# A change to a kernel

A Trainium2 kernel in Tile for eight cores. Each change is traced through the code before it is run; then its result is given, and at the end why.

## The inputs

From the reference program:

~~~python
kernel_name = 'mk_hybrid_d1_jaxref_r8_a6402f'
~~~

The reference program's inputs, by name, type and shape, before any split over the cores:

~~~text
L0_attn_a_x: bfloat16 [16, 512, 128]
L0_attn_a_w_in: bfloat16 [384, 128]
L0_attn_a_b_in: bfloat16 [384]
L0_attn_a_w_out: bfloat16 [128, 128]
L0_attn_a_b_out: bfloat16 [128]
L0_attn_b_Wqkv: bfloat16 [384, 128]
L0_attn_b_Wo: bfloat16 [128, 128]
L0_attn_b_log_xi: bfloat16 [16]
L0_attn_b_pi_gate_logit: bfloat16 [16]
L0_attn_b_e_gate_logit: bfloat16 [16]
L0_ffn_gate_w: bfloat16 [16, 128]
L0_ffn_Wg: bfloat16 [16, 256, 128]
L0_ffn_Wu: bfloat16 [16, 256, 128]
L0_ffn_Wd: bfloat16 [16, 128, 256]
L0_ffn_Ws_g: bfloat16 [256, 128]
L0_ffn_Ws_u: bfloat16 [256, 128]
L0_ffn_Ws_d: bfloat16 [128, 256]
~~~

## The kernel

This version passes the check below.

~~~python
import math
import numpy as np
import concourse.bass as bass
import concourse.tile as tile
from concourse import mybir
F32 = mybir.dt.float32
BF = mybir.dt.bfloat16
HF = mybir.dt.float16
I32 = mybir.dt.int32
AF = mybir.ActivationFunctionType
OP = mybir.AluOpType
AX = mybir.AxisListType
NB = 2
H = 16
RS8 = 1.0 / math.sqrt(8.0)
NEG = -30000.0
BOUND = 60.0
MAGIC = 12582912.0
def input_shard_spec():
    return {"L0_attn_a_x": (("core_a", "core_b", "hbm"), None, None)}
def _consts():
    p = np.arange(128)
    ident = np.eye(128, dtype=np.float32)
    tri = (p[:, None] <= p[None, :]).astype(np.float32)
    ones = np.ones((128, 128), np.float32)
    mk = np.where(p[:, None] > p[None, :], NEG, 0.0).astype(np.float32)
    q64 = np.arange(64)
    mka = np.where((p[:, None] % 64) > q64[None, :], NEG, 0.0)
    mqa = np.where(q64[None, :] > (p[:, None] % 64), NEG, 0.0)
    iota1 = np.broadcast_to((np.arange(64) + 1.0)[None, :], (128, 64))
    ind = np.zeros((128, 512), np.float32)
    ind[0, 0::4] = 1.0
    cb = np.concatenate([ident, tri, ones, mk, mk.T, mka, mqa, iota1, ind], axis=1)
    tok = (np.arange(4)[None, :] * 128 + p[:, None]).astype(np.float32)
    kfrac = np.arange(0, 8, 2, dtype=np.float32) / np.float32(8)
    invf = (np.float32(math.pi) ** (np.float32(1.0) - kfrac)).astype(np.float32)
    th1 = (tok[:, :, None] * invf[None, None, :]).astype(np.float32)
    posc = tok - 256.0
    cf = np.concatenate([ident, th1.reshape(128, 16), posc, np.full((128, 4), -0.5, np.float32), ones], axis=1)
    return cb.astype(np.float16), cf.astype(np.float32)
def kernel(tc, ins, outs):
    nc = tc.nc
    V, A, G, T, S = nc.vector, nc.scalar, nc.gpsimd, nc.tensor, nc.sync
    out = outs[0]
    cb_np, cf_np = _consts()
    cb_d = nc.inline_tensor(cb_np, name="cbf")
    cf_d = nc.inline_tensor(cf_np, name="cfp")
    from contextlib import ExitStack
    es = ExitStack()
    with es:
        cp = es.enter_context(tc.tile_pool(name="cp", bufs=1))
        wp = es.enter_context(tc.tile_pool(name="wp", bufs=2))
        pp = es.enter_context(tc.tile_pool(name="pp", bufs=2, space=bass.MemoryType.PSUM))
        turn = {"n": 0, "alone": False}
        def wtag():
            turn["n"] ^= 1
            return "W1" if turn["alone"] or turn["n"] else "W0"
        def PW(bank=None):
            return pp.tile([128, 512], F32, name="pw", tag=wtag() if bank is None else f"W{bank}", bufs=1)
        def PWB(bank=None):
            return pp.tile([128, 1024], HF, name="pwb", tag=wtag() if bank is None else f"W{bank}", bufs=1)
        def PSB():
            return pp.tile([128, 2048], HF, name="psb", tag="S", bufs=3)
        def both(g0, g1, lead):
            for _ in range(lead):
                next(g0)
                yield
            live = [g0, g1]
            while live:
                for g in list(live):
                    try:
                        next(g)
                        yield
                    except StopIteration:
                        live.remove(g)
        def PS2():
            return pp.tile([128, 2, 512], F32, name="ps2", tag="S", bufs=3)
        def after(inst, dep):
            cls = mybir.DependencyClass.NoSync if inst.ins.engine == dep.ins.engine else mybir.DependencyClass.Sync
            tc.add_manual_dep(inst.ins, dep.ins.name, mybir.DependencyInfo(cls, mybir.DependencyReason.DATA),
                              reason="order")
            return inst
        mark = {}
        PX = ins["L0_attn_a_x"]
        xs_all = cp.tile([128, NB, 128], BF, name="xs")
        S.dma_start(out=xs_all[:], in_=PX[:, :, :].rearrange("b (p r) d -> p b r d", r=4)[:, :, 0, :])
        xs = [xs_all[:, b:b + 1, :] for b in range(NB)]
        winT = cp.tile([128, 1, 384], BF, name="winT")
        S.dma_start_transpose(out=winT[:], in_=ins["L0_attn_a_w_in"][:, :])
        xsT = cp.tile([128, 1, NB * 128], BF, name="xsT")
        S.dma_start_transpose(out=xsT[:], in_=PX[:, :, :].rearrange("b (p r) d -> (b p) r d", r=4)[:, 0, :])
        cf = cp.tile([128, cf_np.shape[1]], F32, name="cf")
        S.dma_start(out=cf[:], in_=cf_d[:, :])
        binb = cp.tile([128, 384], BF, name="binb")
        S.dma_start(out=binb[:], in_=ins["L0_attn_a_b_in"][:].unsqueeze(0).to_broadcast([128, 384]))
        cb = cp.tile([128, cb_np.shape[1]], HF, name="cb")
        S.dma_start(out=cb[:], in_=cb_d[:, :])
        gv = cp.tile([128, 3, 16], BF, name="gv")
        for i, nm in enumerate(["L0_attn_b_pi_gate_logit", "L0_attn_b_e_gate_logit", "L0_attn_b_log_xi"]):
            S.dma_start(out=gv[:, i, :], in_=ins[nm][:].unsqueeze(0).to_broadcast([128, 16]))
        woaT = cp.tile([128, 1, 128], BF, name="woaT")
        S.dma_start_transpose(out=woaT[:], in_=ins["L0_attn_a_w_out"][:, :])
        bout = cp.tile([1, 128], BF, name="bout")
        S.dma_start(out=bout[:], in_=ins["L0_attn_a_b_out"][:].unsqueeze(0))
        xb_all = cp.tile([128, NB, 4, 128], BF, name="xb")
        S.dma_start(out=xb_all[:], in_=PX[:, :, :].rearrange("b (j p) d -> p b j d", p=128))
        xb = [xb_all[:, b] for b in range(NB)]
        gwT = cp.tile([128, 1, 16], BF, name="gwT")
        S.dma_start_transpose(out=gwT[:], in_=ins["L0_ffn_gate_w"][:, :])
        wqkvT = cp.tile([128, 1, 384], BF, name="wqkvT")
        S.dma_start_transpose(out=wqkvT[:], in_=ins["L0_attn_b_Wqkv"][:, :])
        wobT = cp.tile([128, 1, 128], BF, name="wobT")
        S.dma_start_transpose(out=wobT[:], in_=ins["L0_attn_b_Wo"][:, :])
        wsg = cp.tile([128, 1, 256], BF, name="wsg")
        S.dma_start_transpose(out=wsg[:], in_=ins["L0_ffn_Ws_g"][:, :])
        wsu = cp.tile([128, 1, 256], BF, name="wsu")
        S.dma_start_transpose(out=wsu[:], in_=ins["L0_ffn_Ws_u"][:, :])
        wsd = cp.tile([128, 2, 128], BF, name="wsd")
        S.dma_start_transpose(out=wsd[:], in_=ins["L0_ffn_Ws_d"][:, :])
        wgT = cp.tile([128, 1, 4096], BF, name="wgT")
        S.dma_start_transpose(out=wgT[:], in_=ins["L0_ffn_Wg"][:, :, :].rearrange("e f d -> (e f) d"))
        wuT = cp.tile([128, 1, 4096], BF, name="wuT")
        S.dma_start_transpose(out=wuT[:], in_=ins["L0_ffn_Wu"][:, :, :].rearrange("e f d -> (e f) d"))
        wdT = cp.tile([128, 2, 2048], BF, name="wdT")
        S.dma_start_transpose(out=wdT[:], in_=ins["L0_ffn_Wd"][:, :, :].rearrange("e d f -> (e d) f"))
        o = 0
        def take(w):
            nonlocal o
            r = cb[:, o:o + w]
            o += w
            return r
        ident = take(128)
        tri = take(128)
        ones = take(128)
        mk_kq = take(128)
        mk_qk = take(128)
        mka = take(64)
        mqa = take(64)
        iota1 = take(64).rearrange("p (s t) -> p s t", t=2).unsqueeze(1).to_broadcast([128, 16, 32, 2])
        ind = take(512)
        identf = cf[:, 0:128]
        th1 = cf[:, 128:144].rearrange("p (j f) -> p j f", f=4)
        posc = cf[:, 144:148]
        mhalf = cp.tile([128, 4], F32, name="mhalf")
        G.memset(mhalf[:], -0.5)
        onesf = cf[:, 152:280]
        zeros = cp.tile([1, 288], HF, name="zeros")
        G.memset(zeros[:], 0.0)
        QK, VA = [], []
        for b in range(NB):
            t = cp.tile([128, 4, 2, 16, 32], HF, name=f"QK{b}")
            QK.append(t)
            v = cp.tile([128, 4, 16, 9], HF, name=f"VA{b}")
            VA.append(v)
        onesb = cp.tile([128, 128], BF, name="onesb")
        V.memset(onesb[:], 1.0)
        pws = PW()
        T.matmul(pws[:, 0:384], onesb[:], winT[:, 0, :], start=True, stop=True)
        wsum = cp.tile([128, 384], F32, name="wsum")
        A.copy(wsum[:], pws[:, 0:384])
        def ln_stats(x):
            st = wp.tile([128, 4, 6], F32, name="st")
            mv = wp.tile([128, 4, 2], F32, name="mv")
            for j in range(4):
                V.bn_stats(st[:, j, :], x[:, j, :])
            for j in range(4):
                V.bn_aggr(mv[:, j, :], st[:, j, :])
            ve = wp.tile([128, 4], F32, name="ve")
            V.tensor_scalar(ve[:], mv[:, :, 1], 1e-5, None, op0=OP.add)
            rs = wp.tile([128, 4], F32, name="rs")
            G.tensor_tensor(rs[:], ve[:], mhalf[:], op=OP.pow)
            return mv, rs
        def ln_apply(x, mv, rs, dst, act=(), dep=None):
            if act:
                nm = wp.tile([128, 4], F32, name="lnm")
                V.scalar_tensor_tensor(nm[:], mv[:, :, 0], -1.0, rs[:], op0=OP.mult, op1=OP.mult)
            for j in range(4):
                if j in act:
                    A.activation(out=dst[:, j, :], in_=x[:, j, :], func=AF.Identity, scale=rs[:, j:j + 1],
                                 bias=nm[:, j:j + 1])
                else:
                    inst = V.tensor_scalar(dst[:, j, :], x[:, j, :], mv[:, j, 0:1], rs[:, j:j + 1],
                                           op0=OP.subtract, op1=OP.mult)
                    if dep is not None:
                        after(inst, dep)
        xbb = {}
        def row_stats(x):
            st = wp.tile([128, 6], F32, name="sta")
            V.bn_stats(st[:], x[:, 0, :])
            mv = wp.tile([128, 2], F32, name="mva")
            V.bn_aggr(mv[:], st[:])
            ve = wp.tile([128, 1], F32, name="vea")
            V.tensor_scalar(ve[:], mv[:, 1:2], 1e-5, None, op0=OP.add)
            rs = wp.tile([128, 1], F32, name="rsa")
            G.tensor_tensor(rs[:], ve[:], mhalf[:, 0:1], op=OP.pow)
            nmean = wp.tile([128, 1], F32, name="nma")
            V.tensor_scalar(nmean[:], mv[:, 0:1], -1.0, None, op0=OP.mult)
            return nmean, rs
        def attn_a(b):
            pq = PW()
            T.matmul(pq[:, 0:384], xsT[:, 0, 128 * b:128 * b + 128], winT[:, 0, :], start=True, stop=True)
            nmean, rs = row_stats(xs[b])
            yield
            qkv = wp.tile([128, 48, 8], F32, name="qkva")
            qkvf = qkv[:].rearrange("p h d -> p (h d)")
            V.scalar_tensor_tensor(qkvf, wsum[:], nmean[:], pq[:, 0:384], op0=OP.mult, op1=OP.add)
            V.scalar_tensor_tensor(qkvf, qkvf, rs[:], binb[:], op0=OP.mult, op1=OP.add)
            qk = wp.tile([128, 32, 32], HF, name="qka")
            V.memset(qk[:].rearrange("p h r -> p (h r)"), 0.0)
            G.memset(qk[:, 16:32, 24:25], 1.0)
            V.tensor_copy(qk[:, :, 0:8], qkv[:, 0:32, :])
            V.tensor_tensor(qk[:, 0:16, 8:16], qkv[:, 0:16, :], qk[:, 0:16, 0:8], op=OP.subtract)
            V.tensor_tensor(qk[:, 16:32, 16:24], qkv[:, 16:32, :], qk[:, 16:32, 0:8], op=OP.subtract)
            G.tensor_copy(qk[:, 0:16, 16:24], qk[:, 0:16, 0:8])
            G.tensor_copy(qk[:, 16:32, 8:16], qk[:, 16:32, 0:8])
            va = wp.tile([128, 16, 17], HF, name="vaa")
            G.memset(va[:, :, 16:17], 1.0)
            V.tensor_copy(va[:, :, 0:8], qkv[:, 32:48, :])
            V.tensor_tensor(va[:, :, 8:16], qkv[:, 32:48, :], va[:, :, 0:8], op=OP.subtract)
            yield
            ptq = PWB()
            for g in range(8):
                T.transpose(ptq[:, 128 * g:128 * g + 128], qk[:, 4 * g:4 * g + 4, :], ident)
            qkT = wp.tile([128, 8, 128], HF, name="qkaT")
            mark["qkT"] = V.tensor_copy(qkT[:], ptq[:].rearrange("p (a b) -> p a b", b=128))
            def QT(h, sg_):
                return qkT[32 * (h % 4):32 * (h % 4) + 24, h // 4, 64 * sg_:64 * sg_ + 64]
            def KT(h, sg_):
                return qkT[32 * (h % 4):32 * (h % 4) + 24, 4 + h // 4, 64 * sg_:64 * sg_ + 64]
            mx = wp.tile([128, 4, 4], F32, name="mxa")
            for t2 in range(2):
                yield
                s1 = PS2()
                s1v = s1[:, :, 0:256].rearrange("p a (g k) -> p a g k", k=64)
                for g in range(4):
                    for a in range(2):
                        h = 4 * g + 2 * t2 + a
                        for sg_ in range(2):
                            T.matmul(s1v[64 * sg_:64 * sg_ + 64, a, g, :], QT(h, sg_), KT(h, sg_), start=(g == 0),
                                     stop=False, skip_group_check=True)
                for a in range(2):
                    T.matmul(s1v[:, a], ident, mqa.unsqueeze(1).to_broadcast([128, 4, 64]), start=False, stop=True,
                             skip_group_check=True)
                V.tensor_reduce(out=mx[:, 2 * t2:2 * t2 + 2, :], in_=s1v, axis=AX.X, op=OP.max)
            V.tensor_scalar(qk[:, 0:16, 24].rearrange("p (g a) -> p a g", a=4), mx[:], -1.0, None, op0=OP.mult)
            yield
            ptq2 = PWB()
            for g in range(4):
                T.transpose(ptq2[:, 128 * g:128 * g + 128], qk[:, 4 * g:4 * g + 4, :], ident)
            qT2 = wp.tile([128, 4, 128], HF, name="qaT2")
            V.tensor_copy(qT2[:], ptq2[:, 0:512].rearrange("p (a b) -> p a b", b=128))
            pT = wp.tile([128, 4, 4, 64], HF, name="pTa")
            for t2 in range(2):
                yield
                s2 = PS2()
                s2v = s2[:, :, 0:256].rearrange("p a (g k) -> p a g k", k=64)
                for g in range(4):
                    for a in range(2):
                        r0 = 32 * (2 * t2 + a)
                        for sg_ in range(2):
                            sl = slice(64 * sg_, 64 * sg_ + 64)
                            T.matmul(s2v[sl, a, g, :], qkT[r0:r0 + 25, 4 + g, sl], qT2[r0:r0 + 25, g, sl],
                                     start=(g == 0), stop=False, skip_group_check=True)
                for a in range(2):
                    T.matmul(s2v[:, a], ident, mka.unsqueeze(1).to_broadcast([128, 4, 64]), start=False, stop=True,
                             skip_group_check=True)
                mark["pTa"] = A.activation(out=pT[:, 2 * t2:2 * t2 + 2], in_=s2v, func=AF.Exp, scale=RS8)
            yield
            po = PW()
            pov = po[:, 0:272].rearrange("p (h d) -> p h d", d=17)
            for h in range(H):
                for sg_ in range(2):
                    sl = slice(64 * sg_, 64 * sg_ + 64)
                    T.matmul(pov[sl, h, :], pT[sl, h % 4, h // 4, :], va[sl, h, :], start=True, stop=True,
                             skip_group_check=True)
            rc = wp.tile([128, 16], F32, name="rca")
            mark["pv"] = V.reciprocal(rc[:], pov[:, :, 16])
            ol = wp.tile([128, 16, 8], F32, name="ola")
            V.tensor_copy(ol[:], pov[:, :, 8:16])
            on = wp.tile([128, 16, 8], F32, name="ona")
            V.tensor_tensor(on[:], pov[:, :, 0:8], ol[:], op=OP.add)
            V.tensor_tensor(on[:], on[:], rc[:].unsqueeze(2).to_broadcast([128, 16, 8]), op=OP.mult)
            if b == 0:
                pbo = PW()
                after(T.matmul(pbo[:, 0:128], ind[0:1, 0:128], bout[:], start=True, stop=True), mark["pTa"])
                bo = cp.tile([128, 128], F32, name="bo")
                A.copy(bo[:], pbo[:, 0:128])
                for i in range(NB):
                    xbb[i] = wp.tile([128, 4, 128], F32, name="xbb", tag=f"xf0_{i}", bufs=1)
                    G.tensor_tensor(xbb[i][:], xb[i], bo[:].unsqueeze(1).to_broadcast([128, 4, 128]), op=OP.add)
            yield
            pot = PW()
            T.transpose(pot[:, 0:128], on[:].rearrange("p h d -> p (h d)"), identf)
            oT = wp.tile([128, 2, 128, 4], HF, name="oTa")
            V.memset(oT[:].rearrange("p a s r -> p (a s r)"), 0.0)
            V.tensor_copy(oT[:, 0, :, 0], pot[:, 0:128])
            V.tensor_tensor(oT[:, 1, :, 0], pot[:, 0:128], oT[:, 0, :, 0], op=OP.subtract)
            oTf = oT[:].rearrange("p a s r -> p a (s r)")
            pr = PW()
            for j in range(4):
                js = slice(128 * j, 128 * j + 128)
                T.matmul(pr[:, js], oTf[:, 0, js], woaT[:, 0, :], start=True, stop=False)
                T.matmul(pr[:, js], oTf[:, 1, js], woaT[:, 0, :], start=False, stop=True)
            y = wp.tile([128, 4, 128], F32, name="x1", tag=f"x1_{b}", bufs=1)
            V.tensor_tensor(y[:], pr[:].rearrange("p (j d) -> p j d", d=128), xbb[b][:], op=OP.add)
            x1[b] = y
        def head_tiles():
            hd = {"sc": wp.tile([128, 2, 4, 16], F32, name="sc", bufs=1),
                  "scb": wp.tile([128, 2, 4, 16], HF, name="scb", bufs=1)}
            for b in range(NB):
                hd["hb", b] = wp.tile([128, 4, 128], HF, name="hb")
                hd["hT", b] = wp.tile([128, 512], HF, name="hT")
            return hd
        def head(b, x, hd, busy=False):
            pt = PW()
            for j in range(4):
                T.transpose(pt[:, 128 * j:128 * j + 128], x[:, j, :], identf)
            xT32 = wp.tile([128, 512], F32, name="xT32", tag="qka")
            (V.tensor_copy if busy else A.copy)(xT32[:], pt[:])
            mv, rs = ln_stats(x)
            yield "stats"
            ln_apply(x, mv, rs, hd["hb", b], act=(2, 3))
            pl = PW()
            lg = pl[:, 0:64].rearrange("p (j e) -> p j e", e=16)
            for j in range(4):
                T.matmul(lg[:, j, :], xT32[:, 128 * j:128 * j + 128], gwc[:], start=True, stop=True,
                         skip_group_check=True)
            yield
            mx = wp.tile([128, 4], F32, name="mxg")
            V.tensor_reduce(out=mx[:], in_=lg, axis=AX.X, op=OP.max)
            lm = wp.tile([128, 4, 16], F32, name="lm")
            V.tensor_tensor(lm[:], lg, mx[:].unsqueeze(2).to_broadcast([128, 4, 16]), op=OP.subtract)
            V.tensor_tensor(lm[:], lm[:], rs[:, 0:4].unsqueeze(2).to_broadcast([128, 4, 16]), op=OP.mult)
            ex = wp.tile([128, 4, 16], F32, name="ex")
            hd["exi"] = A.activation(out=ex[:], in_=lm[:], func=AF.Exp)
            yield "sums"
            sm = wp.tile([128, 4], F32, name="smg")
            V.tensor_reduce(out=sm[:], in_=ex[:], axis=AX.X, op=OP.add)
            rc = wp.tile([128, 4], F32, name="rcg")
            V.reciprocal(rc[:], sm[:])
            sl = slice(2 * b, 2 * b + 2)
            V.tensor_tensor(hd["sc"][:, :, sl, :], ex[:].rearrange("p (q r) e -> p r q e", r=2),
                            rc[:].rearrange("p (q r) -> p r q", r=2).unsqueeze(3).to_broadcast([128, 2, 2, 16]),
                            op=OP.mult)
            mark["soft"] = G.tensor_copy(hd["scb"][:, :, sl, :], hd["sc"][:, :, sl, :])
            pth = PWB()
            for j in range(4):
                T.transpose(pth[:, 128 * j:128 * j + 128], hd["hb", b][:, j, :], ident)
            V.tensor_copy(hd["hT", b][:], pth[:, 0:512])
        def ffn(xin, li, hd, ys=None):
            x16, hs, xg, wsl, selT, sel, eo = [{} for _ in range(7)]
            hT = [hd["hT", b] for b in range(NB)]
            hb = [hd["hb", b] for b in range(NB)]
            sc, scb, exi = hd["sc"], hd["scb"], hd["exi"]
            if li == 1:
                for b in range(NB):
                    x16[b] = wp.tile([128, 4, 128], HF, name="x16")
                    after(G.tensor_copy(x16[b][:], xin[b][:]), mark["soft"])
            ps = PW()
            for par in range(2):
                sct = T.transpose(ps[0:64, 128 * par:128 * par + 128], sc[:, par].rearrange("p a e -> p (a e)"), identf)
            scT = wp.tile([64, 256], F32, name="scT", bufs=1)
            V.tensor_copy(scT[:], ps[0:64, 0:256])
            top = wp.tile([64, 64], F32, name="top", bufs=1)
            wk = wp.tile([64, 256], F32, name="wk", bufs=1)
            def shared(b, f):
                gu = PS2()
                after(T.matmul(gu[:, 0, :], wsg[:, 0, 128 * f:128 * f + 128], hT[b][:], start=True, stop=True), sct)
                T.matmul(gu[:, 1, :], wsu[:, 0, 128 * f:128 * f + 128], hT[b][:], start=True, stop=True)
                gl = wp.tile([128, 2, 512], HF, name="gls", tag="oTa")
                after(A.activation(out=gl[:, 0, :], in_=gu[:, 0, :], func=AF.Gelu), exi)
                A.copy(gl[:, 1, :], gu[:, 1, :])
                if f == 0:
                    hs[b] = wp.tile([128, 2, 512], HF, name="hs")
                G.tensor_tensor(hs[b][:, f, :], gl[:, 0, :], gl[:, 1, :], op=OP.mult)
            cur = scT
            for r in range(8):
                V.max(top[:, 8 * r:8 * r + 8], cur[:])
                if r < 7:
                    V.match_replace(wk[:], top[:, 8 * r:8 * r + 8], cur[:], -1e30)
                    cur = wk
                if r % 2 == 0:
                    shared(r // 4, (r // 2) % 2)
                yield
            tsw = wp.tile([64, 64], F32, name="tsw", bufs=1)
            V.stream_shuffle(tsw[:], top[:], [(i + 16) % 32 for i in range(32)])
            tm = wp.tile([64, 64], F32, name="tm", bufs=1)
            V.tensor_tensor(tm[:], top[:], tsw[:, ::-1], op=OP.max)
            thr = wp.tile([64, 1], F32, name="thr")
            V.tensor_reduce(out=thr[:], in_=tm[:], axis=AX.X, op=OP.min)
            msk = wp.tile([64, 256], HF, name="msk", bufs=1)
            V.tensor_scalar(msk[:], scT[:], thr[:], None, op0=OP.is_ge)
            yield
            pm = PWB()
            for par in range(2):
                T.transpose(pm[:, 64 * par:64 * par + 64], msk[:, 128 * par:128 * par + 128], ident[0:64, 0:64])
            mt = wp.tile([128, 4, 2, 16], HF, name="mt")
            V.tensor_copy(mt[:].rearrange("p q r e -> p r q e"),
                          pm[:, 0:128].rearrange("p (r q e) -> p r q e", r=2, e=16))
            mtv = mt[:].rearrange("p (b a) r e -> p b (a r) e", b=2)
            pc = PW()
            pos = pc[:, 0:128].rearrange("p (b j e) -> p b j e", b=2, e=16)
            for i in range(3):
                T.matmul(pos[:, :, i + 1:4, :], ones, mtv[:, :, i:i + 1, :].to_broadcast([128, 2, 3 - i, 16]),
                         start=(i == 0), stop=False, skip_group_check=True)
            T.matmul(pc[:, 0:128], tri, mt[:].rearrange("p q r e -> p (q r e)"), start=False, stop=True,
                     skip_group_check=True)
            pmk = wp.tile([128, 8, 16, 2], HF, name="pmk", bufs=1)
            V.tensor_tensor(pmk[:], pc[:, 0:128].rearrange("p (j e) -> p j e", e=16).unsqueeze(3)
                            .to_broadcast([128, 8, 16, 2]),
                            mt[:].rearrange("p q r e -> p (q r) e").unsqueeze(3).to_broadcast([128, 8, 16, 2]),
                            op=OP.mult)
            yield
            po2 = {0: None, 1: None}
            if li == 1:
                pot = PS2()
                for b in range(NB):
                    po2[b] = pot[:, b, :]
                    open_out(po2[b], li, x16[b], hs[b])
            for b in range(NB):
                sel[b] = wp.tile([128, 4, 16, 64], HF, name="sel")
                selT[b] = wp.tile([128, 8, 512], HF, name="selT")
                for j in range(4):
                    V.tensor_tensor(sel[b][:, j].rearrange("p e (s t) -> p e s t", t=2), iota1,
                                      pmk[:, 4 * b + j].unsqueeze(2).to_broadcast([128, 16, 32, 2]), op=OP.is_equal)
                    S.dma_start_transpose(out=selT[b][:, :, 128 * j:128 * j + 128],
                                          in_=sel[b][:, j].rearrange("p e s -> p (e s)"))
                    yield
            mark["selT"] = selT
            def gather(b):
                sf = sel[b][:].rearrange("p j e s -> p j (e s)")
                xg[b] = wp.tile([128, 16, 64], HF, name="xg")
                pg2 = PS2()
                for n in range(2):
                    pg = pg2[:, n, :]
                    for j in range(4):
                        T.matmul(pg, hb[b][:, j, :], sf[:, j, 512 * n:512 * n + 512], start=(j == 0), stop=(j == 3))
                    A.copy(xg[b][:, 8 * n:8 * n + 8, :].rearrange("p e s -> p (e s)"), pg)
                    yield
                pwt = PW()
                wv = pwt[:, 0:16].rearrange("p (q e) -> p q e", e=2)
                for q in range(8):
                    for j in range(4):
                        T.matmul(wv[:, q, :], sf[:, j, 128 * q:128 * q + 128],
                                 scb[:, j % 2, 2 * b + j // 2, 2 * q:2 * q + 2], start=(j == 0), stop=(j == 3),
                                 skip_group_check=True)
                wsl[b] = wp.tile([128, 8], F32, name="wsl")
                V.tensor_copy(wsl[b][0:64, :], wv[0:64, :, 0])
                V.tensor_copy(wsl[b][64:128, :], wv[64:128, :, 1])
                yield
                yield from ffn_back(b, xin[b], li, None if ys is None else ys[b], po2[b], hs[b], xg[b], wsl[b], selT[b])
            yield from both(gather(0), gather(1), 6 if li == 1 else 5)
        def tk(li, j):
            return slice(128 * j, 128 * j + 128) if li == 0 else slice(j, 512, 4)
        def open_out(po, li, x16, hs):
            for j in range(4):
                js = slice(128 * j, 128 * j + 128)
                if li == 1:
                    for jj in range(4):
                        T.matmul(po[32 * jj:32 * jj + 32, js], ident[:, j:128:4], x16[:, jj, :],
                                 start=(j == 0), stop=False, skip_group_check=True)
                for f in range(2):
                    T.matmul(po[:, js], hs[:, f, tk(li, j)], wsd[:, f, :],
                             start=(f == 0 and j == 0 and li == 0), stop=False, skip_group_check=True)
        def ffn_back(b, x, li, y, po, hs, xg, wsl, selT):
            eo = wp.tile([128, 8, 128], HF, name="eo")
            def scatter(po, qs):
                for q in qs:
                    for j in range(4):
                        T.matmul(po[:, 128 * j:128 * j + 128], selT[:, q, tk(li, j)], eo[:, q, :], start=False,
                                 stop=(q == 7), skip_group_check=True)
            for e4 in range(4):
                yield
                gu = PS2()
                g4 = gu[:, 0, :].rearrange("p (e f s) -> p e f s", f=2, s=64)
                u4 = gu[:, 1, :].rearrange("p (e f s) -> p e f s", f=2, s=64)
                for ee in range(4):
                    e = 4 * e4 + ee
                    for f in range(2):
                        c0 = e * 256 + f * 128
                        T.matmul(g4[:, ee, f, :], wgT[:, 0, c0:c0 + 128], xg[:, e, :], start=True, stop=True,
                                 skip_group_check=True)
                        T.matmul(u4[:, ee, f, :], wuT[:, 0, c0:c0 + 128], xg[:, e, :], start=True, stop=True,
                                 skip_group_check=True)
                if e4 == 3:
                    if po is None:
                        po = PS2()[:, 0, :]
                        open_out(po, li, None, hs)
                    scatter(po, range(0, 4))
                gl = wp.tile([128, 512], HF, name="gle")
                A.activation(out=gl[:], in_=gu[:, 0, :], func=AF.Gelu)
                he = wp.tile([128, 4, 2, 64], HF, name="he")
                V.tensor_tensor(he[:].rearrange("p e f s -> p (e f s)"), gl[:], gu[:, 1, :], op=OP.mult)
                pe_ = PW()
                for ee in range(4):
                    e = 4 * e4 + ee
                    sl = slice(64 * (ee % 2), 64 * (ee % 2) + 64)
                    for f in range(2):
                        T.matmul(pe_[sl, 128 * (ee // 2):128 * (ee // 2) + 128], he[:, ee, f, :],
                                 wdT[:, f, 128 * e:128 * e + 128], start=(f == 0), stop=(f == 1),
                                 skip_group_check=True)
                V.tensor_tensor(eo[:, 2 * e4:2 * e4 + 2, :], pe_[:, 0:256].rearrange("p (q d) -> p q d", d=128),
                                wsl[:, 2 * e4:2 * e4 + 2].unsqueeze(2).to_broadcast([128, 2, 128]), op=OP.mult)
            yield
            scatter(po, range(4, 8))
            if li == 0:
                y = wp.tile([128, 4, 128], F32, name="xf", tag=f"xf{li}_{b}", bufs=1)
                V.tensor_tensor(y[:], po.rearrange("p (j d) -> p j d", d=128), x[:], op=OP.add)
                x2[b] = y
            else:
                yf = y[:].rearrange("p j d -> p (j d)")
                V.tensor_copy(yf[:, 0:256], po[:, 0:256])
                A.copy(yf[:, 256:512], po[:, 256:512])
        def make_qT(b, qT, c):
            ptb = PSB()
            t = wp.tile([128, 4, 512], HF, name="qkT", tag=f"qkT{c}")
            for g in range(4):
                for j in range(4):
                    T.transpose(ptb[:, 512 * g + 128 * j:512 * g + 128 * j + 128],
                                QK[b][:, j, c, 4 * g:4 * g + 4, :], ident)
                qT[c, g] = t[:, g, :]
            tf = t[:].rearrange("p c t -> p (c t)")
            V.tensor_copy(tf[:, 0:1024], ptb[:, 0:1024])
            mark["qT", b, c] = (A.copy if b == 0 and c == 1 else V.tensor_copy)(tf[:, 1024:2048], ptb[:, 1024:2048])
        def load_exp(dep):
            after(A.activation(out=dump[:], in_=onesf[0:1, 0:1], func=AF.Exp), dep)
        def attn_b(b, x):
            xn = wp.tile([128, 4, 128], HF, name="xnb", tag="hb")
            mv, rs = ln_stats(x)
            ln_apply(x, mv, rs, xn, act=(2, 3) if b == 0 else (), dep=mark["q12"] if b == 1 else None)
            pt = PWB(b)
            for j in range(4):
                T.transpose(pt[:, 128 * j:128 * j + 128], xn[:, j, :], ident)
            yield
            xnT = wp.tile([128, 512], HF, name="xnbT")
            V.tensor_copy(xnT[:], pt[:, 0:512])
            qk, va = QK[b], VA[b]
            n2 = wp.tile([128, 2, 4, 16], F32, name="n2")
            for c in (1, 0, 2):
                pq = PW(b)
                for j in range(4):
                    T.matmul(pq[:, 128 * j:128 * j + 128], xnT[:, 128 * j:128 * j + 128],
                             wqkvT[:, 0, 128 * c:128 * c + 128], start=True, stop=True)
                if c == 2:
                    vc = (A.copy if b == 0 else V.tensor_copy)(va[:, :, :, 0:8], pq[:].rearrange("p (j h d) -> p j h d", j=4, d=8))
                    if b == 0:
                        load_exp(vc)
                    continue
                qs = wp.tile([128, 512], HF, name="qs")
                first = A.copy(qs[:], pq[:])
                if b == 1:
                    after(first, mark["qT", 0, 0])
                sq = wp.tile([128, 64, 8], BF, name="sq")
                sqf = sq[:].rearrange("p h d -> p (h d)")
                if b == 0:
                    A.activation(out=sqf, in_=pq[:], func=AF.Square)
                else:
                    G.tensor_tensor(sqf, qs[:], qs[:], op=OP.mult)
                t1 = wp.tile([128, 4, 64, 2], HF, name="t1")
                V.tensor_tensor(t1[:].rearrange("p j g t -> p (j g t)"), qs[:], tcos[:].rearrange("p g t -> p (g t)"),
                                op=OP.mult)
                t2 = wp.tile([128, 4, 64, 2], HF, name="t2")
                V.tensor_tensor(t2[:, :, :, ::-1].rearrange("p j g t -> p (j g) t"),
                                qs[:].rearrange("p (g t) -> p g t", t=2), tsin[:], op=OP.mult)
                V.tensor_tensor(qk[:, :, c, :, 0:8], t1[:].rearrange("p j (h f) t -> p j h (f t)", h=16),
                                t2[:].rearrange("p j (h f) t -> p j h (f t)", h=16), op=OP.add)
                V.tensor_reduce(out=n2[:, c].rearrange("p j h -> p (j h)"), in_=sq[:], axis=AX.X, op=OP.add)
                if c == 1:
                    n1 = wp.tile([128, 16], F32, name="n1")
                    V.tensor_reduce(out=n1[:], in_=n2[:, 1].rearrange("p j h -> p h j"), axis=AX.X, op=OP.max)
                    ppn = PS2()
                    pn, pf = ppn[:, 0, :], ppn[:, 1, :]
                    T.transpose(pn[0:16, 0:128], n1[:], identf)
                    km = wp.tile([16, 1], F32, name="km")
                    V.tensor_reduce(out=km[:], in_=pn[0:16, 0:128], axis=AX.X, op=OP.max)
                    dg = wp.tile([16, 16], F32, name="dg")
                    V.tensor_scalar(dg[:], identf[0:16, 0:16], km[:], None, op0=OP.mult)
                    T.matmul(pf[:, 0:16], onesf[0:16, :], dg[:], start=True, stop=True)
                yield
            yield
            qT = {}
            make_qT(b, qT, 1)
            qk2 = wp.tile([128, 4, 16], F32, name="qk2")
            V.tensor_tensor(qk2[:], n2[:, 0], pf[:, 0:16].unsqueeze(1).to_broadcast([128, 4, 16]), op=OP.mult)
            bd = BOUND * math.sqrt(8.0)
            V.tensor_scalar(qk2[:], qk2[:], -0.5 / bd, 0.5 * bd, op0=OP.mult, op1=OP.add)
            V.scalar_tensor_tensor(qk2[:], qk2[:], 0.0, esh[:].unsqueeze(1).to_broadcast([128, 4, 16]),
                                   op0=OP.min, op1=OP.add)
            mark["q12"] = V.tensor_scalar(qk[:, :, 0, :, 12], qk2[:], -60000.0, None, op0=OP.max)
            yield
            make_qT(b, qT, 0)
            yield "qT"
            on = wp.tile([128, 4, 16, 8], HF, name="onb")
            rmin = wp.tile([128, 2], F32, name="rmin")
            for hf in range(2):
                po = pp.tile([128, 4, 8, 9], F32, name="po", tag="W0", bufs=1)
                T.matmul(po[:], zeros[0:1, 0:128], zeros[0:1, 0:288], start=True, stop=False, skip_group_check=True)
                for hp in range(4):
                    for kbs in ((0,), (1,), (2, 3)):
                        yield
                        ps = PS2()
                        offs = {}
                        n = 0
                        for kb in kbs:
                            offs[kb] = n
                            n += 512 - 128 * kb
                        for kb in kbs:
                            c0 = offs[kb]
                            w = 512 - 128 * kb
                            for i in range(2):
                                h = 8 * hf + 2 * hp + i
                                r0 = 32 * (h % 4)
                                T.matmul(ps[:, i, c0:c0 + w], qT[1, h // 4][r0:r0 + 32, 128 * kb:128 * kb + 128],
                                         qT[0, h // 4][r0:r0 + 32, 128 * kb:512], start=True, stop=True,
                                         skip_group_check=True)
                        pT = wp.tile([128, 2, 512], BF, name="pTb", bufs=4)
                        A.activation(out=pT[:, :, 0:n], in_=ps[:, :, 0:n], func=AF.Exp, scale=RS8)
                        if len(kbs) == 1:
                            dg_ = pT[:, :, 0:128]
                            V.tensor_tensor(dg_, dg_, trib[:].unsqueeze(1).to_broadcast([128, 2, 128]), op=OP.mult)
                        else:
                            dg_ = pT[:].rearrange("p i (a c) -> p i a c", a=2)[:, :, :, 0:128]
                            V.tensor_tensor(dg_, dg_, trib[:].unsqueeze(1).unsqueeze(1)
                                            .to_broadcast([128, 2, 2, 128]), op=OP.mult)
                        for i in range(2):
                            h = 8 * hf + 2 * hp + i
                            for kb in kbs:
                                for qb in range(kb, 4):
                                    c0 = offs[kb] + 128 * (qb - kb)
                                    T.matmul(po[:, qb, h % 8, :], pT[:, i, c0:c0 + 128], va[:, kb, h, :],
                                             start=False, stop=(kb == qb), skip_group_check=True)
                V.tensor_reduce(out=rmin[:, hf:hf + 1], in_=po[:, :, :, 8], axis=AX.XY, op=OP.min)
                rc = wp.tile([128, 4, 8], F32, name="rcb")
                V.reciprocal(rc[:], po[:, :, :, 8])
                for j in range(4):
                    V.tensor_tensor(on[:, j, 8 * hf:8 * hf + 8, :], po[:, j, :, 0:8],
                                    rc[:, j, :].unsqueeze(2).to_broadcast([128, 8, 8]), op=OP.mult)
            yield
            V.tensor_scalar(bad[:, 2 * b:2 * b + 2], rmin[:], 1e-27, None, op0=OP.is_lt)
            x3[b] = wp.tile([128, 4, 128], F32, name="x3", tag=f"x1_{b}", bufs=1)
            out_b(b, x, on, x3[b])
        def out_b(b, x, on, y):
            ptb = PWB()
            for j in range(4):
                T.transpose(ptb[:, 128 * j:128 * j + 128], on[:, j].rearrange("p h d -> p (h d)"), ident)
            oT = wp.tile([128, 512], HF, name="oTb")
            V.tensor_copy(oT[:], ptb[:, 0:512])
            pr = PW()
            for j in range(4):
                js = slice(128 * j, 128 * j + 128)
                T.matmul(pr[:, js], oT[:, js], wobT[:, 0, :], start=True, stop=True)
            V.tensor_tensor(y[:], pr[:].rearrange("p (j d) -> p j d", d=128), x[:], op=OP.add)
        def attn_b_slow(b, x, y):
            qT = {}
            make_qT(b, qT, 1)
            make_qT(b, qT, 0)
            va = VA[b]
            on = wp.tile([128, 4, 16, 8], HF, name="onb")
            for h in range(H):
                r0 = 32 * (h % 4)
                st = [PS2(), PS2()]
                sv = [st[0][:, 0, 0:128], st[0][:, 1, 0:256], st[1][:, 0, 0:384], st[1][:, 1, 0:512]]
                mx = wp.tile([128, 4], F32, name="mxs")
                for qb in range(4):
                    nk = 128 * (qb + 1)
                    T.matmul(sv[qb][:, nk - 128:nk], ident, mk_qk, start=True, stop=False, skip_group_check=True)
                    T.matmul(sv[qb], qT[0, h // 4][r0:r0 + 12, 128 * qb:128 * qb + 128],
                             qT[1, h // 4][r0:r0 + 12, 0:nk], start=False, stop=True, skip_group_check=True)
                    V.tensor_reduce(out=mx[:, qb:qb + 1], in_=sv[qb], axis=AX.X, op=OP.max)
                nm = wp.tile([128, 4], F32, name="nms")
                V.tensor_scalar(nm[:], mx[:], -RS8, None, op0=OP.mult)
                po = pp.tile([128, 512], F32, name="po", tag="W0", bufs=1)
                pov = po[:, 0:36].rearrange("p (q d) -> p q d", d=9)
                for qb in range(4):
                    nk = 128 * (qb + 1)
                    pe_ = wp.tile([128, 512], HF, name="pes", tag="gls")
                    A.activation(out=pe_[:, 0:nk], in_=sv[qb], func=AF.Exp, scale=RS8, bias=nm[:, qb:qb + 1])
                    ptb = PWB()
                    for kb in range(qb + 1):
                        T.transpose(ptb[:, 128 * kb:128 * kb + 128], pe_[:, 128 * kb:128 * kb + 128], ident)
                    pts = wp.tile([128, 512], HF, name="pts", tag="gle")
                    A.copy(pts[:, 0:nk], ptb[:, 0:nk])
                    for kb in range(qb + 1):
                        T.matmul(pov[:, qb, :], pts[:, 128 * kb:128 * kb + 128], va[:, kb, h, :],
                                 start=(kb == 0), stop=(kb == qb), skip_group_check=True)
                rc = wp.tile([128, 4], F32, name="rcs")
                V.reciprocal(rc[:], pov[:, :, 8])
                V.tensor_tensor(on[:, :, h, :], pov[:, :, 0:8], rc[:].unsqueeze(2).to_broadcast([128, 4, 8]),
                                op=OP.mult)
            out_b(b, x, on, y)
        def part(g, mark=None):
            for m in g:
                if mark is not None and m == mark:
                    return
                yield
        def drive(*ps):
            live = [[g, 0, n] for g, n in ps]
            while live:
                q = min(live, key=lambda t: t[1] / t[2])
                try:
                    next(q[0])
                    q[1] += 1
                except StopIteration:
                    live.remove(q)
        x1, x2, x3, x4 = [None] * 2, [None] * 2, [None] * 2, [None] * 2
        drive((attn_a(0), 10), (attn_a(1), 10))
        dump = cp.tile([1, 1], F32, name="dump")
        ge = cp.tile([128, 3, 16], F32, name="ge")
        after(A.activation(out=ge[:], in_=gv[:], func=AF.Exp, scale=-1.0), mark["qkT"])
        sg = cp.tile([128, 2, 16], F32, name="sg")
        V.tensor_scalar(sg[:], ge[:, 0:2, :], 1.0, None, op0=OP.add)
        sgr = cp.tile([128, 2, 16], F32, name="sgr")
        V.reciprocal(sgr[:], sg[:])
        cdec = cp.tile([128, 16], F32, name="cdec")
        V.tensor_tensor(cdec[:], sgr[:, 1, :], ge[:, 2, :], op=OP.mult)
        V.tensor_scalar(cdec[:], cdec[:], math.sqrt(8.0), None, op0=OP.mult)
        chi = cp.tile([128, 16], HF, name="chi")
        V.tensor_copy(chi[:], cdec[:])
        clo = cp.tile([128, 16], HF, name="clo")
        V.tensor_tensor(clo[:], cdec[:], chi[:], op=OP.subtract)
        esh = cp.tile([128, 16], F32, name="esh")
        V.tensor_scalar(esh[:], cdec[:], -127.0, 25.0 * math.sqrt(8.0), op0=OP.mult, op1=OP.add)
        V.tensor_scalar(esh[:], esh[:], 0.0, None, op0=OP.min)
        gw32 = cp.tile([128, 16], F32, name="gw32")
        after(G.tensor_copy(gw32[:], gwT[:, 0, :]), mark["qkT"])
        pgm = PW()
        T.matmul(pgm[:, 0:16], onesf, gw32[:], start=True, stop=True)
        gwc = cp.tile([128, 16], F32, name="gwc")
        V.scalar_tensor_tensor(gwc[:], pgm[:, 0:16], -1.0 / 128, gw32[:], op0=OP.mult, op1=OP.add)
        th = cp.tile([128, 4, 16, 4], F32, name="th")
        for j in range(4):
            V.tensor_tensor(th[:, j], th1[:, j, :].unsqueeze(1).to_broadcast([128, 16, 4]),
                            sgr[:, 0, :].unsqueeze(2).to_broadcast([128, 16, 4]), op=OP.mult)
        thf = th[:].rearrange("p j h f -> p (j h f)")
        nn = cp.tile([128, 256], F32, name="nn")
        V.tensor_scalar(nn[:], thf, 1.0 / (2 * math.pi), MAGIC, op0=OP.mult, op1=OP.add)
        V.tensor_scalar(nn[:], nn[:], MAGIC, None, op0=OP.subtract)
        rr = cp.tile([128, 256], F32, name="rr")
        V.scalar_tensor_tensor(rr[:], nn[:], -6.28125, thf, op0=OP.mult, op1=OP.add)
        V.scalar_tensor_tensor(rr[:], nn[:], -(2 * math.pi - 6.28125), rr[:], op0=OP.mult, op1=OP.add)
        V.tensor_scalar(rr[:], rr[:], 3.1415925, -3.1415925, op0=OP.min, op1=OP.max)
        ra = cp.tile([128, 256], F32, name="ra")
        V.scalar_tensor_tensor(ra[:], rr[:], -1.0, rr[:], op0=OP.mult, op1=OP.min)
        V.tensor_scalar(ra[:], ra[:], math.pi / 2, None, op0=OP.add)
        tcos = cp.tile([128, 256, 2], HF, name="tcos")
        after(A.activation(out=tcos[:, :, 0], in_=ra[:], func=AF.Sin), mark["pTa"])
        G.tensor_copy(tcos[:, :, 1], tcos[:, :, 0])
        tsin = cp.tile([128, 256, 2], HF, name="tsin")
        mark["sin"] = after(A.activation(out=tsin[:, :, 0], in_=rr[:], func=AF.Sin), mark["pTa"])
        load_exp(mark["sin"])
        G.tensor_scalar(tsin[:, :, 1], tsin[:, :, 0], -1.0, None, op0=OP.mult)
        def aug(b):
            t = QK[b]
            after(G.memset(t[:].rearrange("p j c h r -> p (j c h r)"), 0.0), mark["soft"])
            G.memset(VA[b][:], 1.0)
            for r, src in ((8, chi), (9, clo)):
                G.tensor_copy(t[:, :, 0, :, r], src[:].unsqueeze(1).to_broadcast([128, 4, 16]))
                G.tensor_scalar(t[:, :, 1, :, r + 2], src[:].unsqueeze(1).to_broadcast([128, 4, 16]), -1.0, None,
                                op0=OP.mult)
                G.tensor_copy(t[:, :, 0, :, r + 2], posc.unsqueeze(2).to_broadcast([128, 4, 16]))
                G.tensor_copy(t[:, :, 1, :, r], posc.unsqueeze(2).to_broadcast([128, 4, 16]))
            G.memset(t[:, :, 1, :, 12], 1.0)
        bad = cp.tile([128, 4], F32, name="bad")
        trib = cp.tile([128, 128], BF, name="trib")
        after(G.tensor_copy(trib[:], tri), mark["pv"])
        for b in range(NB):
            x4[b] = cp.tile([128, 4, 128], BF, name=f"x4_{b}")
        hd0 = head_tiles()
        drive((head(0, x1[0], hd0), 1), (head(1, x1[1], hd0), 1.2))
        for b in range(NB):
            aug(b)
        drive((ffn(x1, 0, hd0), 1))
        b0, b1 = attn_b(0, x2[0]), attn_b(1, x2[1])
        drive((part(b0, "qT"), 8))
        turn["alone"] = True
        drive((b0, 25), (part(b1, "qT"), 10))
        hd1 = head_tiles()
        h0 = head(0, x3[0], hd1, True)
        drive((b1, 25), (part(h0, "stats"), 12))
        turn["alone"] = False
        pb = PW()
        T.matmul(pb[0:1, 0:4], onesf[:, 0:1], bad[:], start=True, stop=True)
        fl = wp.tile([1, 1], F32, name="fl")
        V.tensor_reduce(out=fl[:], in_=pb[0:1, 0:4], axis=AX.X, op=OP.add)
        fi = wp.tile([1, 1], I32, name="fi")
        V.tensor_copy(fi[:], fl[:])
        nbad = nc.values_load(fi[0:1, 0:1], engines=(mybir.EngineType.Activation, mybir.EngineType.PE,
                                                     mybir.EngineType.DVE, mybir.EngineType.Pool),
                              min_val=0, max_val=512)
        drive((h0, 1))
        drive((head(1, x3[1], hd1), 1))
        with tc.If(nbad > 0):
            turn["alone"] = True
            for b in range(NB):
                attn_b_slow(b, x2[b], x3[b])
                drive((head(b, x3[b], hd1), 1))
        turn["alone"] = False
        ov = out[:, :, :].rearrange("(r b) (p j) d -> b p r (j d)", b=2, j=4)
        def exchange(b):
            ev = QK[b][:].rearrange("p j c h r -> p (j c h r)").rearrange("p (r f) -> p r f", r=8).bitcast(BF)
            mine = x4[b][:].rearrange("p j d -> p (j d)")
            if b == 0:
                for i in range(NB):
                    G.tensor_copy(QK[i][:, 0, 0, 0, 0:1], mark["selT"][0][:, 0, 384:385])
                    G.tensor_copy(QK[i][:, 0, 0, 0, 0:1], mark["selT"][1][:, 0, 384:385])
            with tc.collective(replica_groups=[list(range(8))], shared_outs=[ev], sems=1) as cc:
                (recv,) = cc.sems
                inc = cc.remote_dma_broadcast_einops(ev, mine, remote_sem=recv, repeat="R p f -> S p R f")
                cc.wait_inc(recv, inc, acquire=[ev])
            for r in range(0, 8, 4):
                S.dma_start(out=ov[b, :, r:r + 4], in_=ev[:, r:r + 4, :])
        drive((ffn(x3, 1, hd1, x4), 1))
        exchange(0)
        exchange(1)
~~~

## The check

Each version is built for the chip and then run in the instruction-level simulator with its race detector on. The run must end, and the outputs must be finite and agree with the reference within bounds. A version can fail by a data race, a semaphore race, a deadlock, NaN or inf, wrong values, a read of memory that it has not written, or a refusal by the build. The simulator fills memory that was never written with NaN and refuses most reads of bytes that still belong to an earlier tile. Tile gives a tile its slot at its first write; tiles of one tag take their slots in the order in which the code first writes them, while other ready work may be reordered; a deadlock over slots is found when the kernel is built.

## Change 1, to the kernel above

~~~diff
--- before.py
+++ after.py
@@ -568,20 +568,25 @@
                 if c == 1:
                     n1 = wp.tile([128, 16], F32, name="n1")
                     V.tensor_reduce(out=n1[:], in_=n2[:, 1].rearrange("p j h -> p h j"), axis=AX.X, op=OP.max)
-                    ppn = PS2()
-                    pn, pf = ppn[:, 0, :], ppn[:, 1, :]
-                    T.transpose(pn[0:16, 0:128], n1[:], identf)
+                    if b == 0:
+                        ppn = PS2()
+                        pn, pf = ppn[:, 0, :], ppn[:, 1, :]
+                    else:
+                        pn = pf = PW(b)
+                    T.transpose(pn[0:16, 128:256], n1[:], identf)
                     km = wp.tile([16, 1], F32, name="km")
-                    V.tensor_reduce(out=km[:], in_=pn[0:16, 0:128], axis=AX.X, op=OP.max)
+                    V.tensor_reduce(out=km[:], in_=pn[0:16, 128:256], axis=AX.X, op=OP.max)
                     dg = wp.tile([16, 16], F32, name="dg")
                     V.tensor_scalar(dg[:], identf[0:16, 0:16], km[:], None, op0=OP.mult)
                     T.matmul(pf[:, 0:16], onesf[0:16, :], dg[:], start=True, stop=True)
+                    kn = wp.tile([128, 16], F32, name="kn")
+                    V.tensor_copy(kn[:], pf[:, 0:16])
                 yield
             yield
             qT = {}
             make_qT(b, qT, 1)
             qk2 = wp.tile([128, 4, 16], F32, name="qk2")
-            V.tensor_tensor(qk2[:], n2[:, 0], pf[:, 0:16].unsqueeze(1).to_broadcast([128, 4, 16]), op=OP.mult)
+            V.tensor_tensor(qk2[:], n2[:, 0], kn[:].unsqueeze(1).to_broadcast([128, 4, 16]), op=OP.mult)
             bd = BOUND * math.sqrt(8.0)
             V.tensor_scalar(qk2[:], qk2[:], -0.5 / bd, 0.5 * bd, op0=OP.mult, op1=OP.add)
             V.scalar_tensor_tensor(qk2[:], qk2[:], 0.0, esh[:].unsqueeze(1).to_broadcast([128, 4, 16]),
@@ -635,20 +640,22 @@
                 for j in range(4):
                     V.tensor_tensor(on[:, j, 8 * hf:8 * hf + 8, :], po[:, j, :, 0:8],
                                     rc[:, j, :].unsqueeze(2).to_broadcast([128, 8, 8]), op=OP.mult)
-            yield
+            yield "tail"
             V.tensor_scalar(bad[:, 2 * b:2 * b + 2], rmin[:], 1e-27, None, op0=OP.is_lt)
             x3[b] = wp.tile([128, 4, 128], F32, name="x3", tag=f"x1_{b}", bufs=1)
-            out_b(b, x, on, x3[b])
+            yield from out_b(b, x, on, x3[b])
         def out_b(b, x, on, y):
             ptb = PWB()
             for j in range(4):
                 T.transpose(ptb[:, 128 * j:128 * j + 128], on[:, j].rearrange("p h d -> p (h d)"), ident)
             oT = wp.tile([128, 512], HF, name="oTb")
             V.tensor_copy(oT[:], ptb[:, 0:512])
+            yield
             pr = PW()
             for j in range(4):
                 js = slice(128 * j, 128 * j + 128)
                 T.matmul(pr[:, js], oT[:, js], wobT[:, 0, :], start=True, stop=True)
+            yield
             V.tensor_tensor(y[:], pr[:].rearrange("p (j d) -> p j d", d=128), x[:], op=OP.add)
         def attn_b_slow(b, x, y):
             qT = {}
@@ -687,7 +694,8 @@
                 V.reciprocal(rc[:], pov[:, :, 8])
                 V.tensor_tensor(on[:, :, h, :], pov[:, :, 0:8], rc[:].unsqueeze(2).to_broadcast([128, 4, 8]),
                                 op=OP.mult)
-            out_b(b, x, on, y)
+            for _ in out_b(b, x, on, y):
+                pass
         def part(g, mark=None):
             for m in g:
                 if mark is not None and m == mark:
@@ -773,10 +781,14 @@
         b0, b1 = attn_b(0, x2[0]), attn_b(1, x2[1])
         drive((part(b0, "qT"), 8))
         turn["alone"] = True
-        drive((b0, 25), (part(b1, "qT"), 10))
+        drive((part(b0, "tail"), 25), (part(b1, "qT"), 10))
         hd1 = head_tiles()
-        h0 = head(0, x3[0], hd1, True)
-        drive((b1, 25), (part(h0, "stats"), 12))
+        def finish0():
+            yield from b0
+            h = mark["h0"] = head(0, x3[0], hd1, True)
+            yield
+            yield from part(h, "stats")
+        drive((b1, 25), (finish0(), 12))
         turn["alone"] = False
         pb = PW()
         T.matmul(pb[0:1, 0:4], onesf[:, 0:1], bad[:], start=True, stop=True)
@@ -787,7 +799,7 @@
         nbad = nc.values_load(fi[0:1, 0:1], engines=(mybir.EngineType.Activation, mybir.EngineType.PE,
                                                      mybir.EngineType.DVE, mybir.EngineType.Pool),
                               min_val=0, max_val=512)
-        drive((h0, 1))
+        drive((mark["h0"], 1))
         drive((head(1, x3[1], hd1), 1))
         with tc.If(nbad > 0):
             turn["alone"] = True
~~~

### Trace

1. Hunks in order.
 - `attn_b`, `c == 1`: for b = 0 `ppn` stays a two-bank tile of tag S; for b = 1 `pn = pf = PW(b)`, a one-bank tile of tag W1 (`bufs=1`). The transposed statistic moves to columns 128:256. A new `kn` [128,16] F32 in `wp` takes a copy of `pf[:, 0:16]`, and `qk2` reads `kn`.
 - The end of `attn_b` yields `"tail"`, and `out_b` becomes a generator with two yields.
 - `attn_b_slow` exhausts `out_b` in a for loop.
 - The driver stops b0 at `"tail"`. `finish0` resumes it, builds `mark["h0"]`, and runs it to `"stats"`.
 - `drive((h0, 1))` becomes `drive((mark["h0"], 1))`.

2. Can one bank hold both `pn` and `pf`? The tile is [128,512] F32, 2 KiB, so one bank. `T.transpose(pn[0:16, 128:256], n1[:], identf)` writes 16 partitions by 128 columns. `V.tensor_reduce(out=km[:], in_=pn[0:16, 128:256]...)` reads exactly those. Then `dg` comes from `km`, and `T.matmul(pf[:, 0:16], onesf[0:16, :], dg[:], start=True, stop=True)` writes columns 0:16. The Trainium skill's PSUM page says that a `first_mm` matmul clears the written-bits of the whole bank but not its data. The transposed block has been read by then, because the matmul needs `dg`, which needs `km`. Nothing accumulates in the bank. The same chain keeps the PE write and the VectorE read apart in time, so no bank collision arises.

3. For b = 0, `pn = ppn[:, 0, :]` is [128,512], and 128:256 lies inside it. Write and read moved together, so no stale column is read.

4. Is W1 free for `pn` at b = 1? W1 tiles in b1's code order are `pt`, `pq` (c=1), `pn`, `pq` (c=0), `pq` (c=2).
 - `pq` (c=1) is read only by `first = A.copy(qs[:], pq[:])`; for b = 1 the squares come from `qs` on GpSimd. `first` stands before the `pn` transpose, so that tile can be released without anything later.
 - `first` also carries `after(first, mark["qT", 0, 0])`. b0 wrote that mark before it yielded `"qT"`, and b1 starts only after that drive. No cycle forms.
 - The next `pq` (c=0) needs `pn` released. Its last accessor is `V.tensor_copy(kn[:], pf[:, 0:16])`, which is in the same step, before the yield. Had `qk2` still read `pf`, that accessor would come after `pq` (c=0) and (c=2) in one slot, and the build would block. The `kn` copy closes this.

5. Does another generator touch W1 during the first drive with `alone` set? b0 there runs the 24 trips of its hf/hp/kbs loop with `PS2()` (tag S) and `po` in W0. It stops at `yield "tail"`, before `out_b`. W1 therefore belongs to b1 alone.

6. Stopping and resuming b0: `part` does `for m in g: if ... m == mark: return`. The variable `b0` still refers to the generator, so it stays suspended rather than closed. Both last `po` tiles of b0 have their readers (`rmin`, `rc`, the four `on` products) before the `"tail"` yield. b1's first `po` in W0 is created in the next drive, so its release is not waiting on later code.

7. The second drive by counts: b1 has weight 25, `finish0` weight 12.
 - Both start at 0, and `min` takes b1: trip hf=0, hp=0.
 - `finish0` at 0/12 goes next: `bad`, `ptb` (W1), `oT`, yield.
 - b1 reaches 3/25 = 0.12 above 1/12; then `finish0`: `pr` matmuls (W1), yield.
 - After about five b1 steps `finish0` does the y add, ends b0, creates `h` and yields.
 - After about seven, `finish0` runs `head` to `"stats"` and ends.
 Could b1's `out_b` land between `pr` and its add? b1 reaches `"tail"` only after all 24 trips, in its second half of the drive, far later. W1 order is thus `ptb`0, `pr`0, head `pt`, then `ptb`1, `pr`1, each with all its accessors before the next first write.

8. Within `head`, `pt` is written and copied to `xT32` before `"stats"`. `yield from part(h, "stats")` ends at that yield without passing it up, and `h` lives on in `mark["h0"]`. The later drive resumes at `ln_apply`, as it did with `h0`.

9. Is `x3[0]` present when `head(0, x3[0], ...)` is called? That expression runs after `yield from b0` finishes, and b0 sets `x3[b]` right after `"tail"`. The name `mark` inside `finish0` is the kernel's dictionary; `part` shadows it only in its own parameters. `x3[1]` exists once b1 is exhausted, before `head(1, x3[1], hd1)`.

10. Longer lifetimes: b0's `onb` and `rmin` now survive into b1's main loop. Both tags have two slots, with b0 in one and b1 in the other. The third `onb`, in `attn_b_slow`, comes after both are finished. `rcb` is consumed at once. `kn` has two slots for two uses. `oTb` and `qka` (for `xT32`) have two each, with earlier holders done. `x3` shares tag `x1_0` with `x1[0]`, whose last reads were in the first `ffn`.

11. `bad` columns 0:2 are written in `finish0` and 2:4 by b1; both stand before the `pb` matmul in program order, so the flag reads written bytes.

12. `turn["n"]` toggles on every bankless call, even while `alone`. `PW(b)` does not toggle, `PS2` never did, and `out_b` still makes two bankless calls. The parity after the drive is unchanged.

13. Operands: `kn` is a VectorE copy from PSUM to SBUF, and `qk2` now has two SBUF inputs, both starting at partition 0, so the quadrant hang does not apply. SBUF growth is 64 bytes in two slots; PSUM tags still total W0 1, W1 1, S 6, eight banks.

14. `attn_b_slow` drains `out_b` fully, so `y` is written. No other caller of `out_b` is printed.

15. Weighing: no fault was met. The riskiest access is `pf` in the single W1 slot, read across later W1 tiles; `V.tensor_copy(kn[:], pf[:, 0:16])` closes it. The arithmetic is unchanged in value. The forecast is that the version passes, with small residual doubt about scheduling around the single W1 slot.

Verdict before the run: it passes the check (chance of passing: 93 in 100).

### Result

The version passed the check.

## Why change 1 passed

A near version deadlocked:

~~~text
concourse.bass_interp.DeadlockException: Deadlock detected!
Tile pw_1480 (needed by I-1481, InstMatmult from kernel.py::542) is waiting for a slot of tag 'W1' of pool 'pp' (bufs=1); all of that tag's slots are held by pw_1433.
Tile po_1824 (needed by I-1825, InstMatmult from kernel.py::600) is waiting for a slot of tag 'W0' of pool 'pp' (bufs=1); all of that tag's slots are held by po_1627.
If the tiles on a line above must be live at the same time, raise bufs= for their tag or give some of them another tag.
Core 0, ins I-1482, InstMatmult from kernel.py::542 deadlocked waiting for instruction I-1481, InstMatmult from kernel.py::542 to start in instruction I-1482
[cut]
~~~

From that version to this one:

~~~diff
--- before.py
+++ after.py
@@ -580,4 +580,6 @@
                     V.tensor_scalar(dg[:], identf[0:16, 0:16], km[:], None, op0=OP.mult)
                     T.matmul(pf[:, 0:16], onesf[0:16, :], dg[:], start=True, stop=True)
+                    kn = wp.tile([128, 16], F32, name="kn")
+                    V.tensor_copy(kn[:], pf[:, 0:16])
                 yield
             yield
@@ -585,5 +587,5 @@
             make_qT(b, qT, 1)
             qk2 = wp.tile([128, 4, 16], F32, name="qk2")
-            V.tensor_tensor(qk2[:], n2[:, 0], pf[:, 0:16].unsqueeze(1).to_broadcast([128, 4, 16]), op=OP.mult)
+            V.tensor_tensor(qk2[:], n2[:, 0], kn[:].unsqueeze(1).to_broadcast([128, 4, 16]), op=OP.mult)
             bd = BOUND * math.sqrt(8.0)
             V.tensor_scalar(qk2[:], qk2[:], -0.5 / bd, 0.5 * bd, op0=OP.mult, op1=OP.add)
~~~

For b = 1 the statistic now sits in `pn = pf = PW(b)`, the only slot of tag W1. The next tile of that tag is `pq` for c = 0, then `pq` for c = 2, and a tile of one slot can be first written only after the holder's last reader has run. What keeps this right is `V.tensor_copy(kn[:], pf[:, 0:16])`: it stands before the `yield` that precedes `pq` for c = 0, and `qk2` then reads `kn` from SBUF.

The near version differs only in lacking that copy. Its `qk2` read `pf` after both later `pq` tiles in the code, so `pf` could not be released before `pq`, and `qk2` needs `n2[:, 0]`, which comes from that same `pq`: a cycle. The message shows it: pw_1480, whose first write is the `pq` matmul at line 542, waits for W1 held by pw_1433; by the code order of W1 these are `pq` for c = 0 and the `pf` tile. The W0 line (po_1824 behind po_1627) is likely a consequence, since the W0 code is the same in both versions. The slot rule comes from the message and the stated check. In the original kernel the late read was harmless, because `pf` lay in tag S with `bufs=3`.

The trace in hindsight. The forecast was right. Step 4 decided it: it listed the W1 tiles in code order, found that `pf` must be finished before `pq` (c=0), and named the `kn` copy as the line that ends its life. It also foresaw that a late `qk2` read would block, as the near version's run did. Step 7 is loose in one detail: b1's first step there only opens `po` and stops at the `yield` before the first trip, which changes none of its counts. Recounted: 24 trips per b, eight banks (1 + 1 + 6), and in the second drive `finish0` steps after 1, 3, 5 and 7 steps of b1. The result settles the remaining doubt over W1 ordering in the built program; it settles nothing about a chip.

To carry over. When a PSUM value moves into a one-slot tag, list the later tiles of that tag in code order and check that its last reader stands before the first of them; if a reader comes later, check that the value was copied to SBUF first.
